# A change to a kernel

A Trainium2 kernel in raw Bass. Each change is traced through the code before it is run; then its result is given, and at the end why.

## The inputs

The reference program's inputs, by name, type and shape:

~~~text
L0_attn_x: float32 [1, 2048, 256]
L0_attn_Wq: float32 [256, 256]
L0_attn_bq: float32 [256]
L0_attn_Wk: float32 [256, 64]
L0_attn_bk: float32 [64]
L0_attn_Wv: float32 [256, 64]
L0_attn_bv: float32 [64]
L0_attn_Wo: float32 [256, 256]
L0_attn_bo: float32 [256]
L0_ffn_gate_w: float32 [64, 256]
L0_ffn_experts_w1: float32 [64, 176, 256]
L0_ffn_experts_w2: float32 [64, 256, 176]
L0_ffn_shared_gate_up: float32 [704, 256]
L0_ffn_shared_down: float32 [256, 352]
~~~

## The kernel

This version passes the check below. Parts that the changes do not touch are left out, as marked.

~~~python
import concourse.bass as bass
from concourse import mybir
from contextlib import ExitStack
import numpy as np
T, H = 2048, 256
NH, NKV, HD = 16, 4, 16
E, I, K = 64, 176, 6
SI = 2 * I
P = 128
NT = T // P
QB = 512
NB = T // QB
J = NH // NKV
HI = I // 2
CH = H // P
UNITS = NB * NKV
NFILL = 8
MROWS = 3
NBLK = 160
SLOTS = NBLK * P
STEP = 8
ROWS = T * K
RW = H + 1
EPS = 1e-5
BIG = -1.0e30
def preln_attention_moe(nc, x, w_qkv, b_q, b_k, b_v, b_o, w_o, gate, w_sh1, w_sh2, w1, w2, trig, cst, out):
    f32, bf16, i32, u32 = mybir.dt.float32, mybir.dt.bfloat16, mybir.dt.int32, mybir.dt.uint32
    ALU, ACT, AX = mybir.AluOpType, mybir.ActivationFunctionType, mybir.AxisListType
    ds = bass.ds
    q_d = nc.dram_tensor("rotated_q", [NB, J, NKV, HD, QB], bf16).ap()
    k_d = nc.dram_tensor("rotated_k", [NB, NKV, HD, QB], bf16).ap()
    xs_d = nc.dram_tensor("slot_rows", [SLOTS, RW], f32).ap()
    y_d = nc.dram_tensor("expert_rows", [ROWS, H], f32).ap()
    ctx = ExitStack()
    with ctx:
        def sb(name, shape, dt=f32):
            return ctx.enter_context(nc.sbuf_tensor(name, shape, dt))
        def sem(name):
            return ctx.enter_context(nc.semaphore(name))
        x_sb = sb("x_sb", [P, NT * H])
# ... lines 41 to 43 left out
        wo = sb("wo", [P, NKV, H])
# ... lines 45 to 51 left out
        iota_e = c_sb[:, 768:832]
# ... lines 53 to 57 left out
        ident16 = sb("ident16", [P, P], bf16)
        kmask16 = sb("kmask16", [P, P], bf16)
        stats = sb("stats", [P, NT, 6])
# ... lines 61 to 70 left out
        o_nrm = sb("o_nrm", [P, UNITS * QB])
# ... lines 72 to 81 left out
        sums, inv_sums = sb("sums", [P, 16]), sb("inv_sums", [P, 16])
        places = {"k_pad": [k_pad[:, :, :].rearrange("p a b -> p (a b)").bitcast(f32), 0, J * NKV * T // 2],
                  "o_nrm": [o_nrm[:, :], 0, UNITS * QB],
                  "p_ring": [p_ring[:, :, :].rearrange("p a b -> p (a b)"), 0, 8 * QB],
                  "q_aug": [q_aug[:, :, :].rearrange("p a b -> p (a b)").bitcast(f32), 0, UNITS * QB // 2]}
        def lt(n, dt=f32, rows=P, where="k_pad"):
            ap, at, size = places[where]
            places[where][1] += n
            assert at + n <= size, where
            return ap[0:rows, at:at + n] if dt == f32 else ap[0:rows, at:at + n].bitcast(dt)
        hs = lt(4 * QB, rows=HI).rearrange("p (m t) -> p m t", m=4)
        hot = lt(NT * K * E // 2, bf16)
        chosen = lt(NT * E // 2, bf16)
        cum, spare, ones_row = lt(T, rows=E), lt(T), lt(T, rows=E)
        hotT = spare[0:E, :]
        stage = [lt(K * RW, where="o_nrm").rearrange("p (k w) -> p k w", k=K) for _ in range(2)]
        prod = o_nrm[:, 0:NT * K * E // 2]
        xn2_all = p_ring[:, :, :].rearrange("p a b -> p (a b)")
        lg = [xn_flat[:, h * 8 * E:(h + 1) * 8 * E] for h in range(2)]
# ... lines 101 to 103 left out
        top8, idx8, idxf = lt(64), lt(64, u32), lt(64)
        wts = lt(NT * K)
        slot, slot_i = lt(NT * K), lt(NT * K, i32)
# ... lines 107 to 117 left out
        yk = [o_nrm[:, n * K * H:(n + 1) * K * H] for n in range(4)]
        acc = [o_nrm[:, 4 * K * H + n * H:4 * K * H + (n + 1) * H] for n in range(4)]
        bank = [ctx.enter_context(nc.psum_tensor(f"bank{n}", [P, 512], f32)) for n in range(8)]
        bank16 = [b[:, :].bitcast(bf16) for b in bank]
        S_Q = bank[0:4]
        S_K = bank[4:6]
        PV = bank[6]
        passed = sem("passed")
        ld_x = [sem(f"ld_x{n}") for n in range(4)]
        (ld_w, ld_qkv, k_ones, rot_stored, zero_set, ld_c, ld_late, consts16, q_zeroed, k_zeroed, v_ones, dve, pool) = map(sem, (
            "ld_w", "ld_qkv", "k_ones", "rot_stored", "zero_set", "ld_c", "ld_late", "consts16", "q_zeroed", "k_zeroed", "v_ones", "dve_chain", "pool_chain"))
        (xn_ready, xn_used, xnT_ready, q_mm, k_mm, v_mm, rot_terms, rot_done, qk_placed, v_done) = map(sem, (
            "xn_ready", "xn_used", "xnT_ready", "q_mm", "k_mm", "v_mm", "rot_terms", "rot_done",
            "qk_placed", "v_done"))
        (sq_ready, sq_used, sk_ready, p_ready, pv_done, v_staged, max_ready, split_done, mT_ready, mT_copied,
         mrow_placed, o_done, pv_copied, sums_moved, inverted, inv_moved, scale_ready,
         scale_row_set, xb_done) = map(sem, (
            "sq_ready", "sq_used", "sk_ready", "p_ready", "pv_done", "v_staged", "max_ready", "split_done",
            "mT_ready", "mT_copied", "mrow_placed", "o_done", "pv_copied", "sums_moved", "inverted",
            "inv_moved", "scale_ready", "scale_row_set", "xb_done"))
        (wo_mm, x1_done, xn2_ready, xn2_used, xn2T_ready, logit_mm, logit_sub,
         exp_done, chosen_ready) = map(sem, (
            "wo_mm", "x1_done", "xn2_ready", "xn2_used", "xn2T_ready",
            "logit_mm", "logit_sub", "exp_done", "chosen_ready"))
        (hot_mm, hotT_done, late_consts, padded, base_mm, slotT_ready, slotT_mm, past_ready, eob_mm,
         eob_ready, slot_ready, filled, fill_set, staged) = map(sem, (
            "hot_mm", "hotT_done", "late_consts", "padded", "base_mm", "slotT_ready", "slotT_mm",
            "past_ready", "eob_mm", "eob_ready", "slot_ready", "filled", "fill_set", "staged"))
        scattered = [sem(f"scattered{n}") for n in range(2)]
        (sh_mm, sg_ready, hs_ready, shd_mm, sh_added) = map(sem, (
# ... lines 148 to 151 left out
        (idy_ready, xg_T, xgT_ready, up_mm, h_ready, down_mm, y_ready, summed) = map(sem, (
            "idy_ready", "xg_T", "xgT_ready", "up_mm", "h_ready", "down_mm", "y_ready", "summed"))
        yk_loaded = [sem(f"yk_loaded{n}") for n in range(4)]
        out_stored = [sem(f"out_stored{n}") for n in range(4)]
        def wait(eng, s, value):
            if not isinstance(value, int) or value > 0:
                eng.wait_ge(s, value)
        def wait_apart(eng, s, value):
            wait(eng, s, value)
            if not isinstance(value, int):
                eng.sem_inc(passed, 1)
        class Chain:
            def __init__(self, eng, s):
                self.eng, self.s, self.base, self.n = eng, s, 0, 0
            def link(self, ins):
                self.n += 1
                ins.then_inc(self.s, 1)
                wait_apart(self.eng, self.s, self.base + self.n)
            def enter(self, step, per):
                self.start, self.per = self.base + self.n, per
                self.base, self.n = step * per + self.start, 0
            def leave(self, steps):
                assert self.n == self.per
                self.base, self.n = self.start + steps * self.per, 0
        def key_tiles(b):
            return 4 * (b + 1)
        def tiles_before(b, g):
            return g * key_tiles(b) + 8 * b * (b + 1)
        def maxes_before(b, g):
            return g * (16 * (b + 1)) + 32 * b * (b + 1)
        def max_chunks(b):
            return [(tt, c, j) for tt in range(4) for c in range(b + 1) for j in range(J)]
        def chunks_beside(b, mb):
            widths = [QB - P * max(0, st - 4 * b) for st in range(key_tiles(b))]
            costs = [QB + 64 if c < mb else P * (tt + 1) + 64 for tt, c, _ in max_chunks(mb)]
            beside, n, done = [], 0, 0
            for st in range(len(widths)):
                start = n
                while n < len(costs) and (done + costs[n]) * sum(widths) <= sum(widths[:st + 1]) * sum(costs):
                    done += costs[n]
                    n += 1
                beside.append(range(start, n))
            return beside
        def sk_bank(mb, n):
            return S_K[n % 2] if mb is not None else (S_K + S_Q)[n % 4]
        def bodies(eng, body):
            for g in range(2):
                body(0, g, 0, g + 2)
            for b in range(NB):
                if b:
                    with eng.Fori(0, 2) as g:
                        body(b, g, b, g + 2)
                if b + 1 < NB:
                    with eng.Fori(0, 2) as g:
                        body(b, g + 2, b + 1, g)
            for g in range(2):
                body(NB - 1, g + 2, None, g)
        def has_next(mb, mg):
            return mb is not None or mg == 0
# ... lines 211 to 246 left out
            def place_max_rows(u):
                wait_apart(sp, mT_copied, u + 1)
                for j in range(J):
                    rows = slice(32 * j, 32 * j + MROWS)
                    sp.dma_start(q_aug[rows, ds(u, 1), :], m_T[rows, :].unsqueeze(1)).then_inc(mrow_placed, 16)
            def sums_out(u):
                wait_apart(sp, pv_copied, u + 1)
                wait(sp, inverted, u)
                for j in range(J):
                    sp.dma_start(sums[32 * j:32 * j + 32, :],
                                 heads[32 * j + HD:32 * j + HD + 1, :].rearrange("p (r c) -> p r c", c=16)).then_inc(sums_moved, 16)
            def inverses_back(u):
                wait_apart(sp, inverted, u + 1)
                wait(sp, scale_ready, u)
                for j in range(J):
                    sp.dma_start(scale_row[32 * j:32 * j + 1, :].rearrange("p (r c) -> p r c", c=16),
                                 inv_sums[32 * j:32 * j + 32, :]).then_inc(inv_moved, 16)
            def body(b, g, mb, mg):
                if not (isinstance(g, int) and b + g == 0):
                    sums_out(g + (4 * b - 1))
                if has_next(mb, mg):
                    place_max_rows(g + (4 * b + 1))
                if not (isinstance(g, int) and b + g == 0):
                    inverses_back(g + (4 * b - 1))
# ... lines 271 to 276 left out
            def load_weights(it, s):
                expert = sp.value_load(eob[0:1, ds(it * STEP + s, 1)], min_val=0, max_val=E - 1)
                sp.wait_ge(down_mm, it * STEP + (s + 1))
                sp.dma_start(w1s[s % 4].unsqueeze(1), w1[:, ds(expert, 1), :, :]).then_inc(w_loaded[s % 4], 16)
                sp.dma_start(w2s[s % 4].unsqueeze(1), w2[:, ds(expert, 1), :, :]).then_inc(w_loaded[s % 4], 16)
# ... lines 282 to 307 left out
            def stage_v(b, g):
                nst, before = key_tiles(b), tiles_before(b, g)
                for st in range(nst):
                    wait_apart(gp, pv_done, before + (st + 1 - nst))
                    nc.gpsimd.tensor_copy(v_cur[:, nst - 1 - st, :], v_all[:, ds(g * (NT * 32) + st * 32, 32)]).then_inc(v_staged, 1)
            def split(u):
                part = [m_stage[:, :, :].rearrange("p t (j r) -> p t j r", j=J)[:, :, :, r] for r in range(MROWS)]
                neg, r1, r2 = (t[:, :].rearrange("p (t j) -> p t j", t=4) for t in (m_neg, m_r1, m_r2))
                gp.wait_ge(max_ready, u + 1)
                wait_apart(gp, mT_ready, u)
                chain.link(nc.gpsimd.tensor_scalar(m_neg[:, :], m_row[:, :], -1.0, None, ALU.mult))
                chain.link(nc.gpsimd.tensor_copy(part[0], neg))
                chain.link(nc.gpsimd.tensor_tensor(r1, neg, part[0], ALU.subtract))
                chain.link(nc.gpsimd.tensor_copy(part[1], r1))
                chain.link(nc.gpsimd.tensor_tensor(r2, r1, part[1], ALU.subtract))
                nc.gpsimd.tensor_copy(part[2], r2).then_inc(split_done, 1)
            def normalise(u):
                gp.wait_ge(scale_ready, u + 1)
                nc.gpsimd.tensor_tensor(o_nrm[:, ds(u * QB, QB)], heads, scale, ALU.mult).then_inc(o_done, 1)
            def body(b, g, mb, mg):
                if has_next(mb, mg):
                    chain.base, chain.n = g * 5 + (split_links + 5 * (4 * b + 1)), 0
                    split(g + (4 * b + 1))
                stage_v(b, g)
                if not (isinstance(g, int) and b + g == 0):
                    normalise(g + (4 * b - 1))
# ... lines 334 to 359 left out
            def scatter(it, s):
                gp.wait_ge(idy_ready, it * STEP + (s + 1 + STEP))
                wait_apart(gp, y_ready, it * STEP + (s + 3))
                gp.indirect_dma_start(
                    out=y_d[:, :], out_offset=bass.IndirectOffsetOnAxis(ap=ids_y[s].bitcast(u32), axis=0),
                    in_=ys[s], in_offset=None, bounds_check=ROWS - 1, oob_is_err=False).then_inc(y_stored[s], 16)
# ... lines 366 to 369 left out
        def _(act):
            act.wait_ge(zero_set, 1)
            for j in range(J):
                nc.scalar.copy(k_pad[:, j, :].bitcast(f32), zero[:, :].to_broadcast([P, NKV * T // 2])).then_inc(k_zeroed, 1)
            act.sem_inc(xnT_ready, 2)
            with act.Fori(0, NB) as b:
                act.wait_ge(xn_used, b * 4 + 8)
                act.wait_ge(v_mm, b + 1)
                for c in range(CH):
                    nc.scalar.copy(xnT[:, c, :], bank[c][:, :]).then_inc(xnT_ready, 1)
            def copy_max_rows(u):
                act.wait_ge(mT_ready, u + 1)
                wait(act, mrow_placed, u * (16 * J))
                nc.scalar.copy(m_T[:, :], bank16[7][:, 0:QB]).then_inc(mT_copied, 1)
            xs_fill = xs_d.rearrange("(b p) w -> p b w", p=P)
            act.wait_ge(fill_set, 1)
            act.wait_ge(rot_done, NB * 4 + 4)
            def body(b, g, mb, mg):
                before = tiles_before(b, g)
                for st in range(key_tiles(b)):
                    if st == key_tiles(b) // 2:
                        if has_next(mb, mg):
                            copy_max_rows(g + (4 * b + 1))
                        if b >= NB - NFILL // NKV:
                            act.dma_start(xs_fill[:, ds(g * (NBLK // NFILL) + (b - NB + NFILL // NKV) * NKV * (NBLK // NFILL), NBLK // NFILL), :],
                                          fill.unsqueeze(1).to_broadcast([P, NBLK // NFILL, RW])).then_inc(filled, 16)
                    at = 128 * max(0, st - 4 * b)
                    for j in range(J):
                        chunk = 4 * st + j
                        act.wait_ge(sk_ready, before * 4 + (chunk + 1))
                        if j == 0:
                            wait(act, pv_done, before + (st - 1))
                        nc.scalar.activation(p_ring[:, chunk % 8, at:QB], sk_bank(mb, chunk)[:, at:QB], ACT.Exp).then_inc(p_ready, 1)
                    if st == 0:
                        copy_heads(before, g + (4 * b - 1))
            def copy_heads(tiles, u):
                wait(act, pv_done, tiles)
                wait(act, o_done, u)
                if not isinstance(u, int) or u >= 0:
                    nc.scalar.copy(heads, PV[:, :]).then_inc(pv_copied, 1)
            copy_max_rows(0)
            bodies(act, body)
            copy_heads(tiles_before(NB - 1, NKV), UNITS - 1)
            for b in range(NB):
                act.wait_ge(xn2_used, b + 1)
                for c in range(CH):
                    nc.scalar.copy(xn2T[:, c, b * QB:(b + 1) * QB], bank[2 + 2 * (b % 2) + c][:, :]).then_inc(xn2T_ready, 1)
            for h in range(2):
                act.wait_ge(logit_sub, h + 1)
                nc.scalar.activation(ex[h], lg[h], ACT.Exp).then_inc(exp_done, 1)
            act.wait_ge(hot_mm, 1)
            for n in range(2):
                last = nc.scalar.copy(hotT[:, n * 1024:(n + 1) * 1024], bank16[6 + n][0:E, :])
            last.then_inc(hotT_done, 1)
            def stage_tile(b, m):
                if isinstance(b, int):
                    wait(act, scattered[m % 2], m // 2 * (16 * K))
                else:
                    act.wait_ge(scattered[m % 2], b * (32 * K) + m // 2 * (16 * K))
                nc.scalar.copy(stage[m % 2][:, :, 0:H], xn2_all[:, ds(b * (4 * H) + m * H, H)].unsqueeze(1).to_broadcast([P, K, H]))
                nc.scalar.copy(stage[m % 2][:, :, H], row_f[:, ds(b * (4 * K) + m * K, K)]).then_inc(staged, 1)
            act.wait_ge(slot_ready, 1)
            act.wait_ge(xn2_ready, NT)
            act.wait_ge(late_consts, 2)
            def gates_and_tiles(b):
                for m in range(4):
                    act.wait_ge(sh_mm, b * 4 + (m + 1))
                    act.wait_ge(hs_ready, b * 4 + (m + 1))
                    nc.scalar.activation(sg[:, m % 2, :], bank[m % 2][0:HI, :], ACT.Silu).then_inc(sg_ready, 1)
                    stage_tile(b, m)
# ... lines 440 to 445 left out
            def load_rows(it, s):
                act.wait_ge(idy_ready, it * STEP + (s + 1))
                act.dma_start(xg[s].unsqueeze(1), xs_v[:, ds(it * STEP + s, 1), :]).then_inc(xg_loaded[s], 16)
            def silu(it, s):
                act.wait_ge(up_mm, it * STEP + (s + 3))
                act.wait_ge(down_mm, it * STEP + (s + 3))
                nc.scalar.activation(hT[s % 2], bank[2 + s % 2][0:HI, 0:2 * P], ACT.Silu).then_inc(h_ready, 1)
            def copy_y(it, s):
                act.wait_ge(down_mm, it * STEP + (s + 5))
                wait(act, y_stored[s], it * 16)
                nc.scalar.copy(ys[s], bank[4 + s % 2][:, 0:H]).then_inc(y_ready, 1)
            act.sem_inc(h_ready, 2)
            act.sem_inc(y_ready, 2)
# ... lines 459 to 461 left out
            def silu_and_copy(it):
                for s in range(STEP):
                    silu(it + (s + 1) // STEP, (s + 1) % STEP)
                    load_rows(it + (s + 6) // STEP, (s + 6) % STEP)
                    copy_y(it, s)
# ... lines 467 to 478 left out
            with act.Fori(0, NT // 4) as it:
                for h in range(4):
                    act.wait_ge(summed, it * 4 + (h + 5))
                    act.dma_start(out_t[:, ds(it * 4 + h, 1), :], acc[h].unsqueeze(1)).then_inc(out_stored[h], 16)
            for h in range(4):
                act.wait_ge(out_stored[h], 16 * (NT // 4) + 16)
        @block.vector
        def _(v):
# ... lines 487 to 493 left out
            def inv_sqrt(n, at=0):
                var, y, y2, half = mv_all[:, at:at + n, 1], rstd[:, at:at + n], rs_tmp[:, 0, 0:n], rs_tmp[:, 1, 0:n]
                link(nc.vector.tensor_scalar(half, var, EPS, None, ALU.add))
                link(nc.vector.tensor_scalar(y2.bitcast(i32), half.bitcast(i32), 1, None, ALU.logical_shift_right))
                nc.vector.tensor_scalar(half, half, 0.5, None, ALU.mult)
                link(nc.vector.tensor_scalar(y.bitcast(i32), y2.bitcast(i32), -1.0, float(0x5F3759DF), ALU.mult, ALU.add))
                for _ in range(3):
                    link(nc.vector.scalar_tensor_tensor(y2, y, -1.0, y, ALU.mult, ALU.mult))
                    link(nc.vector.tensor_tensor(y2, y2, half, ALU.mult))
                    link(nc.vector.scalar_tensor_tensor(y, y2, 1.5, y, ALU.add, ALU.mult))
            mv_all = mv[:, :].rearrange("p (n w) -> p n w", w=2)
            def statistics(tiles):
                for n in tiles:
                    if n % 4 == 0:
                        v.wait_ge(ld_x[n // 4], 16)
                    last = nc.vector.bn_stats(stats[:, n, :], x_sb[:, n * H:(n + 1) * H])
                link(last)
                for n in tiles:
                    last = nc.vector.bn_aggr(mv[:, 2 * n:2 * n + 2], stats[:, n, :])
                link(last)
                inv_sqrt(len(tiles), tiles[0])
            def normalise_rows(b, used):
                wait(v, xn_used, used)
                for tt in range(4):
                    nc.vector.tensor_scalar(xn[:, tt, :], x_sb[:, ds(b * (4 * H) + tt * H, H)], mv[:, ds(b * 8 + 2 * tt, 1)],
                                            rstd[:, ds(b * 4 + tt, 1)], ALU.subtract, ALU.mult).then_inc(xn_ready, 1)
            v_rows = v_all[:, :].rearrange("p (g m) -> p g m", g=NKV)
            def biases_and_rotation(b):
                for part, (mm, bias, rows) in enumerate(((q_mm, bq, P), (k_mm, bk, 32))):
# ... lines 523 to 525 left out
                    for n, (src, w, tabl) in enumerate(((even, 0, cos), (odd, 1, sin), (even, 0, sin), (odd, 1, cos))):
                        nc.vector.scalar_tensor_tensor(p_ring[0:rows, 4 * part + n, :], src, bias[0:rows, w:w + 1],
                                                       tabl[0:rows, ds(b * QB, QB)], ALU.add, ALU.mult).then_inc(rot_terms, 1)
                v.wait_ge(v_mm, b + 2)
                v_ps = bank[6][:, 0:4 * NKV * HD].rearrange("p (n g d) -> p n g d", n=4, g=NKV)
# ... lines 531 to 547 left out
            def row_max(b, g, n):
                tt, c, j = max_chunks(b)[n]
                src = S_Q[n % 4]
                at = m_part[:, tt * J + j, c:c + 1]
                (v.wait_ge if c < b else lambda *a: wait_apart(v, *a))(sq_ready, maxes_before(b, g) + (n + 1))
                if c < b:
                    nc.vector.reduce_max(at, src[:, :], AX.X).then_inc(sq_used, 1)
                else:
                    w = 128 * (tt + 1)
                    nc.vector.tensor_tensor_reduce(out=src[:, 0:w], in0=src[:, 0:w], in1=qmask[:, 512 - w:512], scale=1.0,
                                                   scalar=-3.0e38, op0=ALU.add, op1=ALU.max, accum_out=at).then_inc(sq_used, 1)
            def row_max_all(b, g, u, between=None):
                wait_apart(v, max_ready, u)
                for n in range(16 * (b + 1)):
                    row_max(b, g, n)
                    if between:
                        between(n + 1)
                v.wait_ge(sq_used, maxes_before(b, g) + 16 * (b + 1))
                wait(v, split_done, u)
                nc.vector.reduce_max(m_row[:, :], m_part[:, :, 0:b + 1], AX.X).then_inc(max_ready, 1)
            def invert_sums(u):
                v.wait_ge(sums_moved, (u + 1) * (16 * J))
                nc.vector.reciprocal(inv_sums[:, :], sums[:, :]).then_inc(inverted, 1)
            def spread_scale(u):
                v.wait_ge(inv_moved, (u + 1) * (16 * J))
                wait_apart(v, o_done, u)
                nc.vector.stream_shuffle(scale, scale_row, [0] * 32).then_inc(scale_ready, 1)
            def body(b, g, mb, mg):
                b_max = mb if mb is not None else 0
                def between(n):
                    if n == 8 * (b_max + 1):
                        invert_sums(g + (4 * b - 1))
                    if n == 14 * (b_max + 1):
                        spread_scale(g + (4 * b - 1))
# ... lines 582 to 585 left out
                else:
                    between(8)
                    between(14)
            row_max_all(0, 0, 0)
            row_max_all(0, 1, 1)
            bodies(v, body)
            invert_sums(UNITS - 1)
            spread_scale(UNITS - 1)
            v.wait_ge(xb_done, NT)
            for h in range(2):
                tiles = range(8 * h, 8 * h + 8)
                for n in tiles:
                    xs = x_sb[:, n * H:(n + 1) * H]
                    v.wait_ge(wo_mm, n + 1)
                    nc.vector.tensor_tensor(xs, bank[n % 2][:, 0:H], xs, ALU.add).then_inc(x1_done, 1)
                v.wait_ge(x1_done, 8 * h + 8)
                for n in tiles:
                    last = nc.vector.bn_stats(stats[:, n, :], x_sb[:, n * H:(n + 1) * H])
                link(last)
                for n in tiles:
                    last = nc.vector.bn_aggr(mv[:, 2 * n:2 * n + 2], stats[:, n, :])
                link(last)
                inv_sqrt(8, 8 * h)
                for n in tiles:
                    nc.vector.tensor_scalar(xn2_all[:, n * H:(n + 1) * H], x_sb[:, n * H:(n + 1) * H], mv[:, 2 * n:2 * n + 1],
                                            rstd[:, n:n + 1], ALU.subtract, ALU.mult).then_inc(xn2_ready, 1)
            def each(t):
                return t.rearrange("p (n e) -> p n e", n=8)
            v.wait_ge(filled, 16 * NFILL)
            for h in range(2):
                v.wait_ge(logit_mm, h + 1)
                logits = each(bank[6 + h][:, :])
                link(nc.vector.reduce_max(row8[h], logits, AX.X))
                nc.vector.tensor_tensor(each(lg[h]), logits, row8[h].unsqueeze(2).to_broadcast([P, 8, E]), ALU.subtract
                                        ).then_inc(logit_sub, 1)
            for h in range(2):
                v.wait_ge(exp_done, h + 1)
                link(nc.vector.reduce_sum(sum8, each(ex[h]), AX.X))
                link(nc.vector.reciprocal(sum8, sum8))
# ... lines 625 to 630 left out
                link(last)
                link(nc.vector.reduce_sum(sum6, each(top8)[:, :, 0:K], AX.X))
                link(nc.vector.reciprocal(sum6, sum6))
                link(nc.vector.tensor_tensor(each(wts[:, h * 8 * K:(h + 1) * 8 * K]), each(top8)[:, :, 0:K],
                                             sum6.unsqueeze(2).to_broadcast([P, 8, K]), ALU.mult))
                link(nc.vector.tensor_copy(idxf, idx8))
                hot_h = hot[:, h * 8 * K * E:(h + 1) * 8 * K * E]
                for t in range(8):
                    last = nc.vector.tensor_tensor(
                        hot_h[:, t * K * E:(t + 1) * K * E].rearrange("p (k e) -> p k e", k=K),
                        iota_e.unsqueeze(1).to_broadcast([P, K, E]),
                        idxf[:, 8 * t:8 * t + K].unsqueeze(2).to_broadcast([P, K, E]), ALU.is_equal)
                link(last)
                with nc.allow_low_precision("sums of six zeros and ones"):
                    nc.vector.reduce_sum(each(chosen[:, h * 8 * E:(h + 1) * 8 * E]),
                                         hot_h.rearrange("p (n k e) -> p n e k", n=8, k=K), AX.X).then_inc(chosen_ready, 1)
            v.wait_ge(hotT_done, 1)
            v.wait_ge(late_consts, 2)
            link(nc.vector.tensor_tensor_scan(cum, ones_row, hotT, 0.0, ALU.mult, ALU.add))
            c_int = cnt.bitcast(i32)
            link(nc.vector.tensor_scalar(c_int[:, 0:1], cum[:, T - 1:T], float(P - 1), None, ALU.add))
            link(nc.vector.tensor_scalar(c_int[:, 1:2], c_int[:, 0:1], -P, None, ALU.bitwise_and))
            nc.vector.tensor_copy(cnt[:, 2:3], c_int[:, 1:2]).then_inc(padded, 1)
            v.wait_ge(base_mm, 1)
            nc.vector.tensor_copy(cnt[:, 4:5], bank[5][0:E, 1:2])
            link(nc.vector.tensor_scalar(cnt[:, 3:4], bank[5][0:E, 0:1], -1.0, None, ALU.add))
            nc.vector.tensor_scalar(past_end, blk_start, cnt[:, 4:5], None, ALU.is_ge).then_inc(past_ready, 1)
            nc.vector.tensor_scalar(cum, cum, cnt[:, 3:4], None, ALU.add).then_inc(slotT_ready, 1)
            for n in range(2):
                v.wait_ge(slotT_mm, n + 1)
                hv = hot[:, n * 8 * K * E:(n + 1) * 8 * K * E].rearrange("p (n k e) -> p n k e", n=8, k=K)
                sv = bank[6 + n][:, :].rearrange("p (n e) -> p n e", n=8)
                for t in range(8):
                    last = nc.vector.tensor_tensor(prod.rearrange("p (n k e) -> p n k e", n=8, k=K)[:, t, :, :], hv[:, t, :, :],
                                                   sv[:, t, :].unsqueeze(1).to_broadcast([P, K, E]), ALU.mult)
                link(last)
                link(nc.vector.reduce_sum(slot[:, n * 8 * K:(n + 1) * 8 * K].rearrange("p (n k) -> p n k", k=K),
                                          prod.rearrange("p (n k e) -> p n k e", n=8, k=K), AX.X))
            nc.vector.tensor_copy(slot_i, slot).then_inc(slot_ready, 1)
            v.wait_ge(eob_mm, 1)
            link(nc.vector.tensor_scalar(past_end[0:1, :], bank[5][0:1, 2:2 + NBLK], float(E - 1), None, ALU.min))
            nc.vector.tensor_copy(eob, past_end[0:1, :]).then_inc(eob_ready, 1)
            v.sem_inc(hs_ready, 2)
            v.sem_inc(sh_added, 2)
            with v.Fori(0, NB) as b:
                v.wait_ge(shd_mm, b * 4 + 4)
                for m in range(4):
                    v.wait_ge(sg_ready, b * 4 + (m + 1))
                    nc.vector.tensor_tensor(hs[:, m, :], bank[2 + m % 2][0:HI, :], sg[:, m % 2, :], ALU.mult).then_inc(hs_ready, 1)
                for tt in range(4):
                    xs = x_sb[:, ds(b * (4 * H) + tt * H, H)]
                    v.wait_ge(shd_mm, b * 4 + (tt + 5))
                    nc.vector.tensor_tensor(xs, bank[4 + tt % 2][:, 0:H], xs, ALU.add).then_inc(sh_added, 1)
            def rows_T(it, s):
                v.wait_ge(xg_T, it * STEP + (s + 5))
                v.wait_ge(up_mm, it * STEP + (s + 1))
                nc.vector.tensor_copy(xgT[s % 2], bank[s % 2][:, 0:H]).then_inc(xgT_ready, 1)
                wait(v, y_stored[s], it * 16)
                nc.vector.tensor_copy(ids_y[s], xg[s][:, H:RW]).then_inc(idy_ready, 1)
            v.sem_inc(xgT_ready, 2)
            v.sem_inc(idy_ready, STEP)
            def blocks(it):
                for s in range(STEP):
                    rows_T(it, s)
            blocks(0)
            with v.Fori(1, NBLK // STEP - 1) as it:
                blocks(it)
            for s in range(STEP):
                rows_T(NBLK // STEP - 1, s)
            v.sem_inc(summed, 4)
            with v.Fori(0, NT // 4) as it:
                chain.enter(it, 4 * (K - 1))
                for h in range(4):
                    v.wait_ge(yk_loaded[h], it * 16 + 16)
                    v.wait_ge(out_stored[h], it * 16 + 16)
                    for k in range(K):
                        prev = x_sb[:, ds(it * (4 * H) + h * H, H)] if k == 0 else acc[h]
                        ins = nc.vector.scalar_tensor_tensor(acc[h], yk[h][:, k * H:(k + 1) * H],
                                                             wts[:, ds(it * (4 * K) + (h * K + k), 1)], prev, ALU.mult, ALU.add)
                        if k < K - 1:
                            link(ins)
                        else:
                            ins.then_inc(summed, 1)
                chain.leave(NT // 4)
        @block.tensor
        def _(pe):
            def mm(o, lhsT, rhs, first=True, last=True):
                return nc.tensor.matmul(o, lhsT, rhs, start=first, stop=last)
            pe.wait_ge(ld_c, 16)
# ... lines 720 to 722 left out
            def rows_to_T(b):
                for tt in range(4):
                    pe.wait_ge(xn_ready, b * 4 + (tt + 1))
                    for c in range(CH):
                        last = nc.tensor.transpose(bank[c][:, tt * P:(tt + 1) * P], xn[:, tt, c * P:(c + 1) * P], ident)
                    last.then_inc(xn_used, 1)
            def qkv(b):
                pe.wait_ge(xnT_ready, b * 2 + 4)
                cols = ((2, 0, P, q_mm), (3, P, P, q_mm), (4, 2 * P, 32, k_mm), (5, 2 * P + 32, 32, k_mm))
                for n, (bk_n, at, m, done) in enumerate(cols):
                    if n % 2 == 0:
                        wait(pe, rot_terms, b * 8 + (2 * n - 4))
                    for c in range(CH):
                        last = mm(bank[bk_n][0:m, :], wqkv[:, c, at:at + m], xnT[:, c, :], c == 0, c == CH - 1)
# ... lines 737 to 751 left out
            def score_q(b, g, n):
                tt, c, j = max_chunks(b)[n]
                w = QB if c < b else 128 * (tt + 1)
                before = maxes_before(b, g)
                wait(pe, sq_used, before + (n - 3))
                mm(S_Q[n % 4][:, 0:w], q_aug[:, ds(g + 4 * b, 1), tt * P:(tt + 1) * P].rearrange("p u t -> p (u t)"),
                   k_pad[:, j, ds(g * T + c * QB, w)]).then_inc(sq_ready, 1)
            def score_k(b, g, mb, st, j):
                n, before = 4 * st + j, tiles_before(b, g)
                at = 128 * max(0, st - 4 * b)
                diagonal = st >= 4 * b
                wait(pe, p_ready, before * 4 + (n - 1 if mb is not None or n < 2 else n - 3))
                o = sk_bank(mb, n)
                last = mm(o[:, at:QB], k_pad[:, j, ds(g * T + st * P, P)],
                          q_aug[:, ds(g + 4 * b, 1), at:QB].rearrange("p u t -> p (u t)"), True, not diagonal)
                if diagonal:
                    last = mm(o[:, at:at + P], ident16[:, :], kmask16[:, :], False, True)
                last.then_inc(sk_ready, 1)
            def p_times_v(b, g, st, j):
                before = tiles_before(b, g)
                at = 128 * max(0, st - 4 * b)
                pe.wait_ge(p_ready, before * 4 + (4 * st + j + 1))
                if j == 0:
                    pe.wait_ge(v_staged, before + (st + 1))
                    if st == 0:
                        wait(pe, pv_copied, g + 4 * b)
                last = mm(PV[32 * j:32 * j + 32, at:QB], v_cur[:, key_tiles(b) - 1 - st, :], p_ring[:, (4 * st + j) % 8, at:QB],
                          st == 0, False)
                if j == J - 1:
                    last.then_inc(pv_done, 1)
            def last_p_times_v(tiles, j):
                pe.wait_ge(p_ready, tiles * 4 + (j - 3))
                if j == 0:
                    pe.wait_ge(v_staged, tiles)
                last = mm(PV[32 * j:32 * j + 32, QB - P:QB], v_cur[:, 0, :], p_ring[:, 4 + j, QB - P:QB], False, True)
                if j == J - 1:
                    last.then_inc(pv_done, 1)
            def transpose_max(u):
                pe.wait_ge(split_done, u + 1)
                wait(pe, mT_copied, u)
                for tt in range(4):
                    last = nc.tensor.transpose(bank16[7][:, tt * P:(tt + 1) * P], m_stage[:, tt, :], ident16[:, :])
                last.then_inc(mT_ready, 1)
# ... lines 795 to 819 left out
                    score_q(0, g, n)
            transpose_max(0)
            bodies(pe, body)
            for j in range(J):
                last_p_times_v(tiles_before(NB - 1, NKV), j)
            pe.wait_ge(ld_late, 16 * 4)
            pe.wait_ge(o_done, UNITS)
            for n in range(NT):
                wait(pe, x1_done, n - 1)
                for g in range(NKV):
                    at = (n // 4 * NKV + g) * QB + n % 4 * P
                    last = mm(bank[n % 2][:, 0:H], o_nrm[:, at:at + P], wo[:, g, :], g == 0, g == NKV - 1)
                last.then_inc(wo_mm, 1)
            def xn2_to_T(b):
                wait(pe, xn2T_ready, 2 * (b - 1))
                for n in range(4 * b, 4 * b + 4):
                    pe.wait_ge(xn2_ready, n + 1)
                    for c in range(CH):
                        last = nc.tensor.transpose(bank[2 + 2 * (b % 2) + c][:, n % 4 * P:(n % 4 + 1) * P],
                                                   xn2_all[:, n * H + c * P:n * H + (c + 1) * P], ident)
                last.then_inc(xn2_used, 1)
            xn2_to_T(0)
            for b in range(NB):
                if b + 1 < NB:
                    xn2_to_T(b + 1)
                pe.wait_ge(xn2T_ready, 2 * b + 2)
                for n in range(4 * b, 4 * b + 4):
                    for c in range(CH):
                        last = mm(bank[6 + n // 8][:, n % 8 * E:(n % 8 + 1) * E], xn2T[:, c, n * P:(n + 1) * P], gate_sb[:, c, :],
                                  c == 0, c == CH - 1)
                if b % 2:
                    last.then_inc(logit_mm, 1)
            pe.wait_ge(chosen_ready, 2)
            for n in range(NT):
                last = nc.tensor.transpose(bank16[6 + n // 8][0:E, n % 8 * P:(n % 8 + 1) * P], chosen[:, n * E:(n + 1) * E], ident16[:, :])
            last.then_inc(hot_mm, 1)
            pe.wait_ge(padded, 1)
            mm(bank[5][0:E, 0:1], tri_before, cnt[:, 2:3])
            mm(bank[5][0:E, 1:2], tri_upto, cnt[:, 2:3]).then_inc(base_mm, 1)
            pe.wait_ge(past_ready, 1)
            mm(bank[5][0:1, 2:2 + NBLK], ones_col, past_end).then_inc(eob_mm, 1)
            pe.wait_ge(slotT_ready, 1)
            for n in range(NT):
                last = nc.tensor.transpose(bank[6 + n // 8][:, n % 8 * E:(n % 8 + 1) * E], cum[:, n * P:(n + 1) * P], ident[0:E, 0:E])
                if n % 8 == 7:
                    last.then_inc(slotT_mm, 1)
            pe.wait_ge(eob_ready, 1)
            pe.sem_inc(shd_mm, 4)
# ... lines 868 to 882 left out
            def rows_T(it, s):
                pe.wait_ge(xg_loaded[s], it * 16 + 16)
                pe.wait_ge(xgT_ready, it * STEP + (s + 1))
                for c in range(CH):
                    last = nc.tensor.transpose(bank[s % 2][:, c * P:(c + 1) * P], xg[s][:, c * P:(c + 1) * P], ident)
                last.then_inc(xg_T, 1)
            def up(it, s):
                pe.wait_ge(w_loaded[s % 4], it * (STEP // 4 * 32) + (s // 4 * 32 + 32))
                pe.wait_ge(xgT_ready, it * STEP + (s + 3))
                pe.wait_ge(h_ready, it * STEP + (s + 1))
                for i in range(2):
                    for c in range(CH):
                        last = mm(bank[2 + s % 2][0:HI, i * P:(i + 1) * P], w1s[s % 4][:, c, i * HI:(i + 1) * HI],
                                  xgT[s % 2][:, c * P:(c + 1) * P], c == 0, c == CH - 1)
                last.then_inc(up_mm, 1)
            def down(it, s):
                pe.wait_ge(h_ready, it * STEP + (s + 3))
                pe.wait_ge(y_ready, it * STEP + (s + 1))
                for i in range(2):
                    last = mm(bank[4 + s % 2][:, 0:H], hT[s % 2][:, i * P:(i + 1) * P], w2s[s % 4][:, i, :], i == 0, i == 1)
                last.then_inc(down_mm, 1)
# ... lines 904 to 922 left out
_INS = ["x", "w_qkv", "b_q", "b_k", "b_v", "b_o", "w_o", "gate", "w_sh1", "w_sh2", "w1", "w2", "trig", "cst"]
def constants():
    freqs = (np.float32(10000.0) ** -(np.arange(0, H, 2, dtype=np.float32) / np.float32(H)))[:HD // 2]
    ang = np.outer(freqs, np.arange(T, dtype=np.float32)).astype(np.float32)
    rows = np.tile(ang.astype(np.float64), (P // (HD // 2), 1))
# ... lines 928 to 940 left out
    def chunks(w, rows):
        return w.reshape(-1, rows, w.shape[-1]).transpose(1, 0, 2)
    def q_cols(w):
        w = w.reshape(-1, NKV, J, HD // 2, 2).transpose(0, 2, 1, 3, 4)
        return [w[..., n].reshape(w.shape[0], -1) for n in range(2)]
    def k_cols(w):
        w = w.reshape(-1, NKV, HD // 2, 2)
        return [w[..., n].reshape(w.shape[0], -1) for n in range(2)]
# ... lines 949 to 952 left out
    wo = np.zeros((J, 32, NKV, H), np.float32)
# ... lines 954 to 971 left out
def kernel(**inputs):
    import concourse.bacc as _bacc
    from concourse.bass_utils import run_bass_kernel_spmd as _run
    arrays = {f"in_{k}": np.ascontiguousarray(v) for k, v in laid_out({k: np.asarray(v) for k, v in inputs.items()}).items()}
    nc = _bacc.Bacc("TRN2", target_bir_lowering=False, num_devices=1)
    args = [nc.dram_tensor(f"in_{n}", arrays[f"in_{n}"].shape, mybir.dt.from_np(arrays[f"in_{n}"].dtype),
                           kind="ExternalInput").ap() for n in _INS]
    out = nc.dram_tensor("out", (1, T, H), mybir.dt.float32, kind="ExternalOutput").ap()
    preln_attention_moe(nc, *args, out)
    r = _run(nc, [arrays], core_ids=[0])
    return r.results[0]["out"]
~~~

## The check

Each version is built for the chip and then run in the instruction-level simulator with its race detector on. The run must end, and the outputs must be finite and agree with the reference within bounds. A version can fail by a data race, a semaphore race, a deadlock, NaN or inf, wrong values, a read of memory that it has not written, or a refusal by the build. The simulator fills memory that was never written with NaN and refuses most reads of bytes that still belong to an earlier tile.

## Change 1, to the kernel above

~~~diff
--- before.py
+++ after.py
@@ -91,7 +91,7 @@
             return ap[0:rows, at:at + n] if dt == f32 else ap[0:rows, at:at + n].bitcast(dt)
         hs = lt(4 * QB, rows=HI).rearrange("p (m t) -> p m t", m=4)
         hot = lt(NT * K * E // 2, bf16)
-        chosen = lt(NT * E // 2, bf16)
+        hot_v = hot.rearrange("p (n k e) -> p n k e", n=NT, k=K)
         cum, spare, ones_row = lt(T, rows=E), lt(T), lt(T, rows=E)
         hotT = spare[0:E, :]
         stage = [lt(K * RW, where="o_nrm").rearrange("p (k w) -> p k w", k=K) for _ in range(2)]
@@ -121,6 +121,7 @@
         bank16 = [b[:, :].bitcast(bf16) for b in bank]
         S_Q = bank[0:4]
         S_K = bank[4:6]
+        C_BANKS = [bank[n] for n in (0, 1, 6, 7)]
         PV = bank[6]
         passed = sem("passed")
         ld_x = [sem(f"ld_x{n}") for n in range(4)]
@@ -136,9 +137,9 @@
             "mT_ready", "mT_copied", "mrow_placed", "o_done", "pv_copied", "sums_moved", "inverted",
             "inv_moved", "scale_ready", "scale_row_set", "xb_done"))
         (wo_mm, x1_done, xn2_ready, xn2_used, xn2T_ready, logit_mm, logit_sub,
-         exp_done, chosen_ready) = map(sem, (
+         exp_done, hot_ready) = map(sem, (
             "wo_mm", "x1_done", "xn2_ready", "xn2_used", "xn2T_ready",
-            "logit_mm", "logit_sub", "exp_done", "chosen_ready"))
+            "logit_mm", "logit_sub", "exp_done", "hot_ready"))
         (hot_mm, hotT_done, late_consts, padded, base_mm, slotT_ready, slotT_mm, past_ready, eob_mm,
          eob_ready, slot_ready, filled, fill_set, staged) = map(sem, (
             "hot_mm", "hotT_done", "late_consts", "padded", "base_mm", "slotT_ready", "slotT_mm",
@@ -417,10 +418,9 @@
             for h in range(2):
                 act.wait_ge(logit_sub, h + 1)
                 nc.scalar.activation(ex[h], lg[h], ACT.Exp).then_inc(exp_done, 1)
-            act.wait_ge(hot_mm, 1)
-            for n in range(2):
-                last = nc.scalar.copy(hotT[:, n * 1024:(n + 1) * 1024], bank16[6 + n][0:E, :])
-            last.then_inc(hotT_done, 1)
+            for n in range(4):
+                act.wait_ge(hot_mm, n + 1)
+                nc.scalar.copy(hotT[:, n * QB:(n + 1) * QB], bank[n][0:E, :]).then_inc(hotT_done, 1)
             def stage_tile(b, m):
                 if isinstance(b, int):
                     wait(act, scattered[m % 2], m // 2 * (16 * K))
@@ -589,19 +589,26 @@
             row_max_all(0, 0, 0)
             row_max_all(0, 1, 1)
             bodies(v, body)
+            def residual(n):
+                xs = x_sb[:, n * H:(n + 1) * H]
+                v.wait_ge(wo_mm, n + 1)
+                nc.vector.tensor_tensor(xs, C_BANKS[n % 4][:, 0:H], xs, ALU.add).then_inc(x1_done, 1)
+                if n % 8:
+                    statistics2(n - 1)
+            def statistics2(n):
+                v.wait_ge(x1_done, n + 1)
+                return nc.vector.bn_stats(stats[:, n, :], x_sb[:, n * H:(n + 1) * H])
             invert_sums(UNITS - 1)
+            v.wait_ge(xb_done, NT)
+            for n in range(4):
+                residual(n)
             spread_scale(UNITS - 1)
-            v.wait_ge(xb_done, NT)
             for h in range(2):
                 tiles = range(8 * h, 8 * h + 8)
                 for n in tiles:
-                    xs = x_sb[:, n * H:(n + 1) * H]
-                    v.wait_ge(wo_mm, n + 1)
-                    nc.vector.tensor_tensor(xs, bank[n % 2][:, 0:H], xs, ALU.add).then_inc(x1_done, 1)
-                v.wait_ge(x1_done, 8 * h + 8)
-                for n in tiles:
-                    last = nc.vector.bn_stats(stats[:, n, :], x_sb[:, n * H:(n + 1) * H])
-                link(last)
+                    if n >= 4:
+                        residual(n)
+                link(statistics2(8 * h + 7))
                 for n in tiles:
                     last = nc.vector.bn_aggr(mv[:, 2 * n:2 * n + 2], stats[:, n, :])
                 link(last)
@@ -634,17 +641,10 @@
                 link(nc.vector.tensor_tensor(each(wts[:, h * 8 * K:(h + 1) * 8 * K]), each(top8)[:, :, 0:K],
                                              sum6.unsqueeze(2).to_broadcast([P, 8, K]), ALU.mult))
                 link(nc.vector.tensor_copy(idxf, idx8))
-                hot_h = hot[:, h * 8 * K * E:(h + 1) * 8 * K * E]
-                for t in range(8):
-                    last = nc.vector.tensor_tensor(
-                        hot_h[:, t * K * E:(t + 1) * K * E].rearrange("p (k e) -> p k e", k=K),
-                        iota_e.unsqueeze(1).to_broadcast([P, K, E]),
-                        idxf[:, 8 * t:8 * t + K].unsqueeze(2).to_broadcast([P, K, E]), ALU.is_equal)
-                link(last)
-                with nc.allow_low_precision("sums of six zeros and ones"):
-                    nc.vector.reduce_sum(each(chosen[:, h * 8 * E:(h + 1) * 8 * E]),
-                                         hot_h.rearrange("p (n k e) -> p n e k", n=8, k=K), AX.X).then_inc(chosen_ready, 1)
-            v.wait_ge(hotT_done, 1)
+                nc.vector.tensor_tensor(hot_v[:, 8 * h:8 * h + 8], iota_e.unsqueeze(1).unsqueeze(1).to_broadcast([P, 8, K, E]),
+                                        each(idxf)[:, :, 0:K].unsqueeze(3).to_broadcast([P, 8, K, E]), ALU.is_equal
+                                        ).then_inc(hot_ready, 1)
+            v.wait_ge(hotT_done, 4)
             v.wait_ge(late_consts, 2)
             link(nc.vector.tensor_tensor_scan(cum, ones_row, hotT, 0.0, ALU.mult, ALU.add))
             c_int = cnt.bitcast(i32)
@@ -656,16 +656,12 @@
             link(nc.vector.tensor_scalar(cnt[:, 3:4], bank[5][0:E, 0:1], -1.0, None, ALU.add))
             nc.vector.tensor_scalar(past_end, blk_start, cnt[:, 4:5], None, ALU.is_ge).then_inc(past_ready, 1)
             nc.vector.tensor_scalar(cum, cum, cnt[:, 3:4], None, ALU.add).then_inc(slotT_ready, 1)
-            for n in range(2):
-                v.wait_ge(slotT_mm, n + 1)
-                hv = hot[:, n * 8 * K * E:(n + 1) * 8 * K * E].rearrange("p (n k e) -> p n k e", n=8, k=K)
-                sv = bank[6 + n][:, :].rearrange("p (n e) -> p n e", n=8)
-                for t in range(8):
-                    last = nc.vector.tensor_tensor(prod.rearrange("p (n k e) -> p n k e", n=8, k=K)[:, t, :, :], hv[:, t, :, :],
-                                                   sv[:, t, :].unsqueeze(1).to_broadcast([P, K, E]), ALU.mult)
-                link(last)
-                link(nc.vector.reduce_sum(slot[:, n * 8 * K:(n + 1) * 8 * K].rearrange("p (n k) -> p n k", k=K),
-                                          prod.rearrange("p (n k e) -> p n k e", n=8, k=K), AX.X))
+            prod_v = prod.rearrange("p (n k e) -> p n k e", n=8, k=K)
+            for h in range(2):
+                v.wait_ge(slotT_mm, h + 1)
+                slots = bank[6 + h][:, :].rearrange("p (n e) -> p n e", n=8).unsqueeze(2).to_broadcast([P, 8, K, E])
+                link(nc.vector.tensor_tensor(prod_v, hot_v[:, 8 * h:8 * h + 8], slots, ALU.mult))
+                link(nc.vector.reduce_sum(slot[:, h * 8 * K:(h + 1) * 8 * K].rearrange("p (n k) -> p n k", k=K), prod_v, AX.X))
             nc.vector.tensor_copy(slot_i, slot).then_inc(slot_ready, 1)
             v.wait_ge(eob_mm, 1)
             link(nc.vector.tensor_scalar(past_end[0:1, :], bank[5][0:1, 2:2 + NBLK], float(E - 1), None, ALU.min))
@@ -700,17 +696,22 @@
             v.sem_inc(summed, 4)
             with v.Fori(0, NT // 4) as it:
                 chain.enter(it, 4 * (K - 1))
-                for h in range(4):
-                    v.wait_ge(yk_loaded[h], it * 16 + 16)
-                    v.wait_ge(out_stored[h], it * 16 + 16)
+                for pair in range(2):
                     for k in range(K):
-                        prev = x_sb[:, ds(it * (4 * H) + h * H, H)] if k == 0 else acc[h]
-                        ins = nc.vector.scalar_tensor_tensor(acc[h], yk[h][:, k * H:(k + 1) * H],
-                                                             wts[:, ds(it * (4 * K) + (h * K + k), 1)], prev, ALU.mult, ALU.add)
-                        if k < K - 1:
-                            link(ins)
-                        else:
-                            ins.then_inc(summed, 1)
+                        for h in (2 * pair, 2 * pair + 1):
+                            if k == 0:
+                                v.wait_ge(yk_loaded[h], it * 16 + 16)
+                                v.wait_ge(out_stored[h], it * 16 + 16)
+                            else:
+                                wait_apart(v, dve, chain.base + chain.n - (1 if k < K - 1 or h % 2 == 0 else 0))
+                            prev = x_sb[:, ds(it * (4 * H) + h * H, H)] if k == 0 else acc[h]
+                            ins = nc.vector.scalar_tensor_tensor(acc[h], yk[h][:, k * H:(k + 1) * H],
+                                                                 wts[:, ds(it * (4 * K) + (h * K + k), 1)], prev, ALU.mult, ALU.add)
+                            if k < K - 1:
+                                chain.n += 1
+                                ins.then_inc(dve, 1)
+                            else:
+                                ins.then_inc(summed, 1)
                 chain.leave(NT // 4)
         @block.tensor
         def _(pe):
@@ -823,12 +824,15 @@
             for j in range(J):
                 last_p_times_v(tiles_before(NB - 1, NKV), j)
             pe.wait_ge(ld_late, 16 * 4)
-            pe.wait_ge(o_done, UNITS)
             for n in range(NT):
-                wait(pe, x1_done, n - 1)
+                if n % 4 == 0:
+                    pe.wait_ge(o_done, n // 4 * NKV + NKV)
+                if n == 2:
+                    pe.wait_ge(pv_copied, UNITS)
+                wait(pe, x1_done, n - 3)
                 for g in range(NKV):
                     at = (n // 4 * NKV + g) * QB + n % 4 * P
-                    last = mm(bank[n % 2][:, 0:H], o_nrm[:, at:at + P], wo[:, g, :], g == 0, g == NKV - 1)
+                    last = mm(C_BANKS[n % 4][:, 0:H], o_nrm[:, at:at + P], wo[:, g, :], g == 0, g == NKV - 1)
                 last.then_inc(wo_mm, 1)
             def xn2_to_T(b):
                 wait(pe, xn2T_ready, 2 * (b - 1))
@@ -849,10 +853,12 @@
                                   c == 0, c == CH - 1)
                 if b % 2:
                     last.then_inc(logit_mm, 1)
-            pe.wait_ge(chosen_ready, 2)
             for n in range(NT):
-                last = nc.tensor.transpose(bank16[6 + n // 8][0:E, n % 8 * P:(n % 8 + 1) * P], chosen[:, n * E:(n + 1) * E], ident16[:, :])
-            last.then_inc(hot_mm, 1)
+                pe.wait_ge(hot_ready, n // 8 + 1)
+                for k in range(K):
+                    last = mm(bank[n // 4][0:E, n % 4 * P:(n % 4 + 1) * P], hot_v[:, n, k, :], ident16[:, :], k == 0, k == K - 1)
+                if n % 4 == 3:
+                    last.then_inc(hot_mm, 1)
             pe.wait_ge(padded, 1)
             mm(bank[5][0:E, 0:1], tri_before, cnt[:, 2:3])
             mm(bank[5][0:E, 1:2], tri_upto, cnt[:, 2:3]).then_inc(base_mm, 1)
~~~

### Trace

1. The hunks, in order.
   - Buffers: `chosen` (512 words of `k_pad`) goes and `hot_v` is a view of `hot`; later `lt` offsets in `k_pad` drop by 512 words.
   - `C_BANKS` = banks 0, 1, 6, 7 is added, and `chosen_ready` becomes `hot_ready`.
   - ScalarE copies `hotT` in four pieces from fp32 banks 0 to 3; `hotT_done` now ends at 4.
   - VectorE residuals: `residual`, `statistics2`, four residuals before `spread_scale(UNITS - 1)`, and the `xb_done` wait moved up.
   - VectorE one-hot and slot products become single 4-D instructions.
   - The combine loop interleaves two accumulators.
   - TensorE: `wo` matmuls over `C_BANKS`, with staged `o_done`, a `pv_copied` wait and `x1_done` at `n - 3`.
   - TensorE: the one-hot sum becomes six accumulating matmuls per tile into banks 0 to 3.

2. Space and views. `k_pad` loses 512 words, so nothing grows. `hot` holds 16·6·64 = 6144 bf16 elements, which matches `n=NT, k=K` with e = 64. `hot_v[:, n, k, :]` is [128, 64] with unit step, a legal bf16 stationary operand beside bf16 `ident16`. The printed lines name no remaining user of `chosen`.

3. `hotT` pieces. TensorE increments `hot_mm` at n = 3, 7, 11, 15, after writing `bank[n // 4]`. ScalarE's trip n waits for n + 1, reads `bank[n][0:E, :]` and writes columns n·512 to n·512 + 511. VectorE waits `hotT_done` 4 before the scan. The counts agree.

4. Can the early residuals deadlock? `residual(2)` needs `wo_mm` 3, and TensorE at n = 2 waits `pv_copied` 16. That comes from `copy_heads(..., UNITS - 1)`, which needs `pv_done` and `o_done` 15. Unit 14's scale is spread inside `bodies`, so `o_done` 15 does not depend on the moved `spread_scale(15)`. TensorE first needs `o_done` 16 at n = 12, and by then VectorE has passed `residual(3)` and spread the scale. No cycle appears here.

5. The moved `v.wait_ge(xb_done, NT)` now precedes `spread_scale(UNITS - 1)`. If the producer of `xb_done` were queued behind `normalise(UNITS - 1)`, this would be a cycle. The lines that increment `xb_done` are left out, so the point stays open and carries little weight.

6. Bank ownership when the `wo` matmuls begin. Banks 0 and 1 served the last scores through `(S_K + S_Q)[n % 4]`. `last_p_times_v` at j = 3 waits `p_ready` at tiles·4, so every Exp has read them. Bank 6 is `PV`, and `if n == 2: pe.wait_ge(pv_copied, UNITS)` covers its last reader. Bank 7's last reader is `copy_max_rows(15)`. It precedes the final `copy_heads` in ScalarE's strict FIFO, so `pv_copied` 16 covers it too.

7. Reuse within the loop. n = 4 rewrites bank 0 and waits `x1_done` 1, which is `residual(0)`. n = 9 rewrites bank 1 after `x1_done` 6, which is `residual(5)`. n = 15 rewrites bank 7 after `x1_done` 12, which is `residual(11)`. Inside the loop the ring of four is sound. When TensorE leaves the loop, however, only `x1_done` 12 has been demanded, so residuals 12 to 15 may be outstanding on banks 0, 1, 6 and 7.

8. Who writes those four banks next? `xn2_to_T(0)` waits `xn2_ready` up to 4 and writes banks 2 and 3. `xn2_to_T(1)` waits `xn2_ready` up to 8 and writes banks 4 and 5. Then b = 0 waits `pe.wait_ge(xn2T_ready, 2 * b + 2)`, that is 2, and writes `bank[6 + n // 8]` for n = 0, which is bank 6, columns 0 to 63. Does any wait put `residual(14)`, which reads `C_BANKS[14 % 4][:, 0:H]` = bank 6, before that write?

9. Following VectorE's order: with h = 0 it runs residuals up to 7, aggregates, and issues the `xn2_ready` increments 1 to 8. Only then does h = 1 begin with `residual(8)`. So `xn2_ready` 8 says nothing about residuals 8 to 15. TensorE already has `x1_done` 12 from n = 15, so `xn2_ready` 8 is met without delay. The remaining wait, `xn2T_ready` 2, comes from ScalarE, which waits only `xn2_used` 1 from TensorE. Neither leads back to `x1_done` 15.

10. The two accesses are thus unordered: TensorE's logit matmuls for tiles 0 to 3 write bank 6, columns 0 to 255, while `residual(14)` reads bank 6, columns 0 to 255. `residual(14)` waits `wo_mm` 15, which bounds it from below only. In the old code residuals used banks 0 and 1, apart from the logits. The Trainium skill's PSUM page says that a TensorE write and a VectorE read on one bank and quadrant are not arbitrated and collide, so even disjoint columns would not help. Simulated timing may happen to put the residual first, since transposes and a ScalarE copy come between, but no semaphore does so.

11. Could b = 1 or bank 7 widen the fault? Logits for tiles 4 to 7 also go to bank 6, at columns 256 and up, and `xn2_to_T(2)` sits ahead of them. That waits `xn2_ready` 9 to 12, issued after `residual(15)`, so b = 1 is ordered. Tiles 8 to 15 in bank 7 are ordered likewise. The hole is b = 0 only.

12. The residual statistics. `residual(n)` for n % 8 ≠ 0 calls `statistics2(n - 1)`, waiting `x1_done` n. Tiles 0 to 6 and 8 to 14 are covered, and `link(statistics2(8 * h + 7))` adds 7 and 15. Each tile is read after its own sum lands.

13. One-hot matmuls. Each tile's six matmuls start with k = 0 as first, and groups follow one another, so clearing the bits of the bank harms no open group. Banks 0 and 1 are read by residuals 12 and 13 and banks 2 to 5 by ScalarE. `xn2_ready` 16 and `xn2T_ready` 8 precede, so these writes are ordered.

14. One-hot and slot products. Both are four dimensions including the partition, with one PSUM input at most. `hot_ready` increments per half and TensorE waits `n // 8 + 1`. The `link` between product and reduction remains.

15. Combine loop, pair 0. k = 0 leaves n = 2. At k = 1, h = 0 waits base + 1 and h = 1 waits base + 2, each its own previous step. At k = 5, n = 10: h = 0 waits 9 and h = 1 waits 10, both right. Pair 1 ends at n = 20 = 4·(K − 1), so `leave` holds.

16. Weighing. The finding on bank 6 rests wholly on printed lines and exists as a missing order on every schedule. The `xb_done` producer is unseen and ranks below it. The forecast is that the race detector reports TensorE's first logits in bank 6 against `residual(14)`.

Verdict before the run: it fails with a data race (chance of passing: 6 in 100).

### Result

The version failed with a data race.

~~~text
PsumBankConflict: PSUM bank conflict (core 0): PE WRITE(bank6) and the earlier DVE READ(bank6) both use PSUM bank 6, partitions 0-31, and nothing orders them: the earlier instruction is DVE instruction #1129 and engine PE is only synchronized with DVE instructions through #1123.
Prior Instruction I-6653 : DVE TensorTensor wait:S[wo_mm]>=15 out=[dt.float32@x_sb_set+3584:[[4096, 128], [1, 256]]] in=[dt.float32@bank6_set:[[512, 128], [1, 256]], dt.float32@x_sb_set+3584:[[4096, 128], [1, 256]]] op=AluOpType.add  update:S[x1_done]++1
Current Instruction I-13702 :  PE Matmult wait:S[xn2T_ready]>=2 out=[dt.float32@bank6_set:[[512, 128], [1, 64]]] in=[dt.float32@gate_sb_set:[[128, 128], [1, 64]], dt.float32@xn2T_set:[[4096, 128], [1, 128]]] start_tensor_calc=True stop_tensor_calc=False tile_size=(128, 128) tile_position=(0, 0) 
~~~

## Trying a fix

Steps 8 to 10 found this fault. PE's I-13702 starts the logits in `bank6` after `xn2T_ready` 2; DVE #1129, waiting `wo_mm` 15, is `residual(14)`. PE knows DVE through #1123, `residual(11)`, from `x1_done` 12. A wait before the first logits must count `residual(14)`.

~~~diff
--- before.py
+++ after.py
@@ -848,4 +848,6 @@
                     xn2_to_T(b + 1)
                 pe.wait_ge(xn2T_ready, 2 * b + 2)
+                if b == 0:
+                    pe.wait_ge(x1_done, NT)
                 for n in range(4 * b, 4 * b + 4):
                     for c in range(CH):
~~~

The wait for `x1_done` 16 puts every residual read before the first logit write, on bank 6 and also on banks 0, 1 and 7. No cycle arises: TensorE has issued all 16 `wo_mm` increments by then, and VectorE reaches `residual(15)` without needing logits. No count or buffer changes. The remaining risk is a second fault in parts the run had not reached: the one-hot matmuls, the 4-D products or the interleaved combine. Their counts and orders hold in the printed code. Chance of passing: 88 in 100.

The patched version passed the check.

The run confirms that waiting for `x1_done` 16 orders the `bank6` accesses, and that the rest of the change passes the check with it; the patched version was not run on a chip. This cures the fault. A count of 15 would do for `residual(14)`; the 16th adds `residual(15)`, on bank 7, whose first logits the waits for `xn2_ready` 9 to 12 in `xn2_to_T(2)` already order after it. It gives up the overlap of the first four tiles' logits with the last residuals. No other printed place needs mending.

## Why change 1 failed

The deciding rule comes from the Trainium skill's PSUM page and is enforced by the simulator: a TensorE write and a VectorE read on one bank and quadrant must be ordered. Before the change, the residuals read `bank[n % 2]`, so banks 0 and 1, apart from the logits in banks 6 and 7.

A chip would be exposed too, with `PSUM_COLLISION` and wrong reads if the accesses overlap; not run.

The trace in hindsight. Steps 8 to 10 decided it, and they hold. The doubt in step 5, which rested on the left-out lines that raise `xb_done`, is settled: the patched version keeps that order of waits and runs to the end. The narrowing to b = 0 in step 11 agrees with the patched version, which adds its wait there alone.

To carry over. When a bank ring is widened onto banks that a later phase writes, check that the later phase's first write to each shared bank is ordered, by a direct wait or a chain of them, after the ring's last reader of that bank, since the in-loop wait alone may leave the final ring's worth outstanding.
